# A change to a kernel

A Trainium2 kernel in raw Bass. Each change is traced through the code before it is run; then its result is given, and at the end why.

## The inputs

The reference program's inputs, by name, type and shape:

~~~text
x: float32 [6250, 32]
src: int32 [200000]
dst: int32 [200000]
edge_attr_3: float32 [200000, 3]
edge_attr_32: float32 [200000, 32]
L0_gnn_W: float32 [512, 32]
L0_gnn_b: float32 [32]
L1_gnn_w: float32 [4, 32, 32]
L1_gnn_fc_w: float32 [1, 64]
L1_gnn_fc_b: float32 [1]
L1_gnn_bias: float32 [32]
L2_gnn_W1a: float32 [32, 128]
L2_gnn_b1a: float32 [128]
L2_gnn_W2a: float32 [128, 32]
L2_gnn_b2a: float32 [32]
L2_gnn_W1b: float32 [32, 128]
L2_gnn_b1b: float32 [128]
L2_gnn_W2b: float32 [128, 32]
L2_gnn_b2b: float32 [32]
L3_gnn_lin0_w: float32 [32, 32]
L3_gnn_lin0_b: float32 [32]
L3_gnn_en1_w: float32 [128, 32]
L3_gnn_en1_b: float32 [128]
L3_gnn_en2_w: float32 [1024, 128]
L3_gnn_en2_b: float32 [1024]
L3_gnn_conv_bias: float32 [32]
L3_gnn_gru_wih: float32 [96, 32]
L3_gnn_gru_whh: float32 [96, 32]
L3_gnn_gru_bih: float32 [96]
L3_gnn_gru_bhh: float32 [96]
~~~

## The kernel

This version passes the check below. Parts that the changes do not touch are left out, as marked.

~~~python
import concourse.bass as bass
from concourse import mybir
from contextlib import ExitStack
F32 = mybir.dt.float32
I32 = mybir.dt.int32
ALU = mybir.AluOpType
ACT = mybir.ActivationFunctionType
AXX = mybir.AxisListType.X
P = 128
D = 32
ROW = 40
W_SRC, W_DST, W_SLO, W_DLO, W_A3, W_A32 = 0, 1, 2, 3, 4, 7
NY = 16
HEADS = 4
EH = 128
# ... lines 16 to 21 stand in the diff
    def __init__(self, engine, sem, base=0):
        self.engine, self.sem, self.base, self.n = engine, sem, base, 0
    def __call__(self, instruction):
        self.n += 1
        instruction.then_inc(self.sem, 1)
        self.engine.wait_ge(self.sem, self.base + self.n)
    def turn(self, i, each):
        return Steps(self.engine, self.sem, self.base + self.n + i * each)
    def skip(self, count):
        self.n += count
def shapes(n_nodes, n_edges):
    k = Kit()
# ... lines 34 to 45 left out
    k.TURNS = k.NT // body
# ... lines 47 to 56 left out
def spread(vector, parts=P):
    return vector.rearrange("(a f) -> a f", a=1).to_broadcast([parts, vector.shape[0]])
def column(vector):
    return vector.rearrange("(p a) -> p a", a=1)
def zero_psum(k, flat, banks, done):
    for b in range(banks):
        last = k.nc.tensor.matmul(flat[:, b * 512:(b + 1) * 512], k.zeros[:, 0:P], k.zeros[:, :],
                                  start=True, stop=True)
    last.then_inc(done, 1)
def layernorm_relu(k, step, x, h, big, small, squares_summed, scaled):
    v = k.nc.vector
    wide = [P, k.NB, D]
# ... lines 69 to 73 left out
    v.tensor_scalar(small[:, 1, :], small[:, 1, :], 1.0 / D, 1e-5, ALU.mult, ALU.add).then_inc(squares_summed, 1)
    step.engine.wait_ge(scaled, 1)
# ... lines 76 to 78 left out
def layernorm_root(k, act, small, squares_summed, scaled):
    act.wait_ge(squares_summed, 1)
    k.nc.scalar.activation(small[:, 1, :], small[:, 1, :], ACT.Sqrt).then_inc(scaled, 1)
def load_and_prepare(k, a):
    nc = k.nc
    with ExitStack() as ctx:
        sb = lambda n, s, d=F32: ctx.enter_context(nc.sbuf_tensor(n, s, d))
        sem = semaphores(k, ctx)
# ... lines 87 to 99 left out
        x_cleared, loaded, consts = sem("x_cleared"), sem("loaded"), sem("consts")
        pad_made, padded, turned, steps = sem("pad_made"), sem("padded"), sem("turned"), sem("prep_steps")
        squares_summed, scaled = sem("squares_summed0"), sem("scaled0")
# ... lines 103 to 105 left out
        def _(sp):
            def load(out, in_):
                sp.dma_start(out, in_).then_inc(loaded, 16)
# ... lines 109 to 161 left out
        def _(pe):
            pe.wait_ge(consts, 5)
            pe.wait_ge(loaded, 16 * n_loads[0])
# ... lines 165 to 170 left out
            flip(tp[0:D, 3, 0:D], lin_rows[:, :], k.ident[0:D, 0:D]).then_inc(turned, 1)
        @block.vector
        def _(dve):
# ... lines 174 to 177 left out
            dve.wait_ge(loaded, 16 * n_loads[0])
# ... lines 179 to 186 left out
            dve.wait_ge(turned, 1)
# ... lines 188 to 196 left out
def place_edges(k, a):
    nc = k.nc
    T1 = k.TC + 1
    with ExitStack() as ctx:
        sb = lambda n, s, d=F32: ctx.enter_context(nc.sbuf_tensor(n, s, d))
        sem = semaphores(k, ctx)
# ... lines 203 to 210 left out
        tiles = sb("tiles", [P, 2, k.NB])
        last = sb("last", [P, 2, k.NB])
# ... lines 213 to 217 left out
        sums = ctx.enter_context(nc.psum_tensor("count_sums", [P, 2, 2, P], F32))
        loaded, cleared, counted, summed = sem("keys_in"), sem("keys_cleared"), sem("counted"), sem("summed")
        steps, numbered, table, tabled = sem("place_steps"), sem("numbered"), sem("table"), sem("tabled")
        block = ctx.enter_context(nc.Block())
        @block.sync
        def _(sp):
            sp.wait_ge(cleared, 1)
            for s, name in enumerate(("src", "dst")):
                sp.dma_start(keys[:, s, 0:k.TC], a[name][0:k.TC * P].rearrange("(p t) -> p t", p=P)).then_inc(loaded, 16)
                sp.dma_start(keys[0:k.REM, s, k.TC:T1], column(a[name][k.TC * P:k.E])).then_inc(loaded, 16)
# ... lines 228 to 246 left out
        def _(dve):
# ... lines 248 to 267 left out
            for s in range(2):
# ... lines 269 to 276 left out
                wide = [P, k.BC, k.NB]
# ... lines 278 to 300 left out
def sort_edges(k, a):
    nc = k.nc
    C = 11
    turns = k.TC // (2 * C)
    assert turns * 2 * C == k.TC
    with ExitStack() as ctx:
        sb = lambda n, s, d=F32: ctx.enter_context(nc.sbuf_tensor(n, s, d))
        sem = semaphores(k, ctx)
        attr3 = sb("attr3", [P, k.TC + 1, 3])
        rows = [sb(f"rows{h}", [P, C, ROW]) for h in range(2)]
        to = [sb(f"to{h}", [P, 2, C], I32) for h in range(2)]
        loaded = sem("attr3_in")
        attr_in = [sem(f"attr32_in{h}") for h in range(2)]
        packed, free, put, cleared = sem("packed"), sem("rows_free"), sem("placed"), sem("rows_cleared")
# ... lines 315 to 373 left out
def read_sorted(k):
    nc = k.nc
    C = k.NT // Q // Q
    with ExitStack() as ctx:
        sb = lambda n, s, d=F32: ctx.enter_context(nc.sbuf_tensor(n, s, d))
        sem = semaphores(k, ctx)
# ... lines 380 to 387 left out
        used, steps, made, stored = sem("sorted_used"), sem("read_steps"), sem("harm_made"), sem("harm_stored")
        n = k.NT // C
        view = [k.edges[s].rearrange("(p t) w -> p t w", p=P) for s in range(2)]
        K = 8
# ... lines 392 to 410 left out
        def _(dve):
# ... lines 412 to 414 left out
            with dve.Fori(0, n // 2) as i:
                for h in range(2):
                    c = 2 * i + h
                    step = Steps(dve, steps, c * K)
                    at = bass.ds(c * C, C)
# ... lines 420 to 466 left out
def project_nodes(k, name, src, rhs, width, sinks, sink, finish=None, store=None):
    nc, G = k.nc, k.G
    with ExitStack() as ctx:
        sb = lambda n, s, d=F32: ctx.enter_context(nc.sbuf_tensor(f"{name}_{n}", s, d))
        pb = lambda n, s: ctx.enter_context(nc.psum_tensor(f"{name}_{n}", s, F32))
        sem = semaphores(k, ctx, f"{name}_")
        group, flat = sb("group", [P, G, D]), sb("flat", [D, G * P])
        turned_ps, product = pb("turned_ps", [D, 1024]), pb("product", [P, 512])
        copied, turned, flattened = sem("copied"), sem("turned"), sem("flattened")
        multiplied, sunk, steps, stored = sem("multiplied"), sem("sunk"), sem("steps"), sem("stored")
# ... lines 477 to 525 left out
def harmonic_table(k):
    nc, G = k.nc, k.G
    with ExitStack() as ctx:
        sb = lambda n, s, d=F32: ctx.enter_context(nc.sbuf_tensor(n, s, d))
        sem = semaphores(k, ctx)
        group, flat, wide = sb("t0_group", [P, G, D]), sb("t0_flat", [D, G * P]), sb("t0_wide", [P, 2, G, NY * D])
        turned_ps = ctx.enter_context(nc.psum_tensor("t0_turned", [D, 1024], F32))
        product = ctx.enter_context(nc.psum_tensor("t0_product", [P, 6, 512], F32))
        copied, turned, flattened = sem("t0_copied"), sem("t0_turned_s"), sem("t0_flattened")
        multiplied, taken, stored = sem("t0_multiplied"), sem("t0_taken"), sem("t0_stored")
# ... lines 536 to 577 left out
def gather(k, pool, s, c, q, free, copied, started, index, table, into, landed, before=0):
# ... lines 579 to 588 left out
        last = k.nc.scalar.activation(hot[:, u, :], k.iota[:, :], ACT.Abs, bias=k.neglo[s][:, bass.ds(c * U + u, 1)])
# ... lines 590 to 592 left out
def blocks_of(k, engine, s, c):
    return [engine.value_load(k.tile_block[0:1, s, bass.ds(c * U + (U + u), 1)], min_val=0, max_val=k.NB - 1)
            for u in range(U)]
def harmonic_layer(k):
    nc, s = k.nc, 1
    with ExitStack() as ctx:
        sb = lambda n, sh, d=F32: ctx.enter_context(nc.sbuf_tensor(n, sh, d))
        pb = lambda n, sh: ctx.enter_context(nc.psum_tensor(n, sh, F32))
        sem = semaphores(k, ctx)
        index = [sb(f"h_index{q}", [P, U], I32) for q in range(Q)]
        got = [sb(f"h_got{q}", [P, U, NY * D]) for q in range(Q)]
        harm = [sb(f"h_harm{q}", [P, U, NY]) for q in range(Q)]
        attr = [sb(f"h_attr{q}", [P, U, D]) for q in range(Q)]
        hot = [sb(f"h_hot{q}", [P, U, P]) for q in range(Q)]
        msg = [sb(f"h_msg{q}", [P, U, D]) for q in range(Q)]
        hidden = [sb(f"h_hidden{q}", [P, U * P]) for q in range(Q)]
        turned = [sb(f"h_turned{q}", [D, U * P]) for q in range(2)]
        product = [sb(f"h_product{h}", [P, U, NY * D]) for h in range(2)]
        big, small = sb("ln_big1", [P, k.NB, D]), sb("ln_small1", [P, 2, k.NB])
        sums = pb("h_sums", [P, 2048])
        turned_ps = [pb(f"h_turned_ps{h}", [D, U * P]) for h in range(2)]
        hidden_ps = [pb(f"h_hidden_ps{h}", [P, U * P]) for h in range(2)]
        free, copied, started = sem("h_free"), sem("h_copied"), sem("h_started")
        landed, base = k.landed, k.landed_base
        loaded = [sem(f"h_loaded{q}") for q in range(Q)]
        stored = [sem(f"h_stored{q}") for q in range(Q)]
        near, made, flipped, flat = sem("h_near"), sem("h_made"), sem("h_flipped"), sem("h_flat")
        hidden_done, hidden_made, multiplied, msg_made = sem("h_hid_done"), sem("h_hid_made"), sem("h_multiplied"), sem("h_msg_made")
        steps, squares_summed, scaled = sem("h_steps"), sem("squares_summed1"), sem("scaled1")
# ... lines 622 to 624 left out
        def _(sp):
            with sp.Fori(0, k.TURNS) as i:
                for q in range(Q):
# ... lines 628 to 630 left out
                    sp.dma_start(attr[q][:, :, :], rows[:, bass.ds(c * U, U), W_A32:W_A32 + D]).then_inc(loaded[q], 16)
# ... lines 632 to 637 left out
        def _(act):
            for q in range(Q):
                act.sem_inc(stored[q], 16)
            with act.Fori(0, k.TURNS) as i:
                for q in range(Q):
# ... lines 643 to 646 left out
                    nc.scalar.activation(turned[q % 2][:, :], turned_ps[q % 2][:, :], ACT.Copy).then_inc(flat, 1)
                    act.wait_ge(near, c + 1)
                    one_hot_of(k, hot[q]).then_inc(made, 1)
# ... lines 650 to 653 left out
                    act.dma_start(k.hid_dram[:, bass.ds(c * (U * P), U * P)], hidden[q][:, :]).then_inc(stored[q], 16)
            for q in range(Q):
                act.wait_ge(stored[q], 16 * (k.TURNS + 1))
            layernorm_root(k, act, small, squares_summed, scaled)
        @block.tensor
        def _(pe):
            pe.sem_inc(free, Q)
            zero_psum(k, sums, 4, steps)
            with pe.Fori(0, k.TURNS) as i:
                for q in range(Q):
                    c = i * Q + q
                    at = blocks_of(k, pe, s, c)
                    pe.wait_ge(loaded[q], 32 * i + 32)
# ... lines 667 to 669 left out
                    pe.wait_ge(flat, c + 1)
                    nc.tensor.matmul(hidden_ps[q % 2][:, :], k.en1[:, :], turned[q % 2][:, :], start=True, stop=True).then_inc(hidden_done, 1)
                    pe.wait_ge(made, c + 1)
                    pe.wait_ge(msg_made, c + 3)
# ... lines 674 to 678 left out
        def _(dve):
            v = nc.vector
            dve.sem_inc(msg_made, 2)
            with dve.Fori(0, k.TURNS) as i:
                for q in range(Q):
                    c = i * Q + q
                    dve.wait_ge(msg_made, c + 1)
                    dve.wait_ge(landed[q], i * (16 * U) + (base + 16 * U))
                    dve.wait_ge(loaded[q], 32 * i + 32)
# ... lines 688 to 691 left out
                    last.then_inc(multiplied, 1)
                    dve.wait_ge(multiplied, c + 1)
                    v.tensor_reduce(msg[q][:, :, :].rearrange("p u o -> p (u o)"),
                                    product[q % 2][:, :, :].rearrange("p u (o j) -> p (u o) j", j=NY), AXX, ALU.add).then_inc(msg_made, 1)
            dve.wait_ge(free, k.TURNS * Q + Q)
# ... lines 697 to 701 left out
def attention_tables(k):
    nc = k.nc
    with ExitStack() as ctx:
        sb = lambda n, s, d=F32: ctx.enter_context(nc.sbuf_tensor(n, s, d))
        sem = semaphores(k, ctx)
# ... lines 707 to 711 left out
        steps, ready, turned, reduced, spread_s, stored = (sem(f"at_{n}") for n in ("steps", "ready", "turned", "reduced", "spread", "stored"))
# ... lines 713 to 715 left out
        def _(dve):
# ... lines 717 to 721 left out
            v.tensor_reduce(least[:, 0:1], moved[:, :, :].rearrange("p b h -> p (b h)"), AXX, ALU.min).then_inc(ready, 1)
            dve.wait_ge(turned, 1)
            v.tensor_reduce(row[:, 0:1], ps[0:1, 0:P], AXX, ALU.min).then_inc(reduced, 1)
# ... lines 725 to 730 left out
        def _(pe):
            pe.wait_ge(ready, 1)
            nc.tensor.transpose(ps[0:1, 0:P], least[:, 0:1], k.ident[:, :]).then_inc(turned, 1)
# ... lines 734 to 741 left out
def attention_maxima(k):
    nc, s = k.nc, 0
    with ExitStack() as ctx:
        sb = lambda n, sh, d=F32: ctx.enter_context(nc.sbuf_tensor(n, sh, d))
        sem = semaphores(k, ctx)
        index = [sb(f"m_index{q}", [P, U], I32) for q in range(Q)]
        got = [sb(f"m_got{q}", [P, U, HEADS]) for q in range(Q)]
        hot = [sb(f"m_hot{q}", [P, U, P]) for q in range(Q)]
# ... lines 750 to 752 left out
        free, copied, started = sem("m_free"), sem("m_copied"), sem("m_started")
        landed, base = k.landed, k.landed_base
        near, made, diag_made, spread_s, taken, kept = (sem(f"m_{n}") for n in ("near", "made", "diag_made", "spread", "taken", "kept"))
# ... lines 756 to 762 left out
        def _(act):
            with act.Fori(0, k.TURNS) as i:
                for q in range(Q):
# ... lines 766 to 768 left out
                    act.wait_ge(near, c + 1)
                    one_hot_of(k, hot[q]).then_inc(made, 1)
        @block.tensor
        def _(pe):
            pe.sem_inc(free, Q)
            with pe.Fori(0, k.TURNS) as i:
                for q in range(Q):
                    c = i * Q + q
                    pe.wait_ge(made, c + 1)
# ... lines 778 to 784 left out
        def _(dve):
            v = nc.vector
            def keep(i, q, half):
                c = i * Q + q
                dve.wait_ge(free, c + 1 + Q)
                v.tensor_reduce(best[half][:, :], spread_ps[half][:, :, :].rearrange("p u (h e) -> p (u h) e", h=HEADS),
                                AXX, ALU.max).then_inc(taken, 1)
                at = blocks_of(k, dve, s, c)
                dve.wait_ge(taken, c + 3)
                for u in range(U):
                    to = k.most[:, bass.ds(at[u], 1), :].rearrange("p a h -> p (a h)")
                    v.tensor_tensor(to, to, best[half][:, u * HEADS:(u + 1) * HEADS], ALU.max).then_inc(kept, 1)
                    dve.wait_ge(kept, c * U + (u + 1))
            def spread_out(i, q, half):
                dve.wait_ge(landed[q], i * (16 * U) + (base + 16 * U))
                wide = [P, U * HEADS, P]
                v.tensor_tensor(diag[half][:, :, :, :].rearrange("p u h e -> p (u h) e"),
                                k.ident[:, :].unsqueeze(1).to_broadcast(wide),
                                got[q][:, :, :].rearrange("p u h -> p (u h)").unsqueeze(2).to_broadcast(wide),
                                ALU.mult).then_inc(diag_made, 1)
            dve.sem_inc(taken, 2)
            with dve.Fori(0, k.TURNS) as i:
# ... lines 807 to 812 left out
    k.landed_base += 1 * k.TURNS * 16 * U
def attention_scores(k):
    nc = k.nc
    with ExitStack() as ctx:
        steps = semaphores(k, ctx)("own_steps")
# ... lines 818 to 820 left out
        def _(dve):
            v = nc.vector
            step = Steps(dve, steps)
            wide = [P, k.NB, HEADS]
            step(v.tensor_scalar(k.own[:, :, 0:HEADS], k.scores[:, :, 0:HEADS], k.fcb[:, 0:1], None, ALU.add))
            step(v.tensor_scalar(own_t[:, :, :], k.most[:, :, :], k.least[:, 0:1], None, ALU.subtract))
            step(v.tensor_tensor(own_t[:, :, :], own_t[:, :, :], k.own[:, :, 0:HEADS], ALU.add))
            step(v.scalar_tensor_tensor(k.own[:, :, HEADS:2 * HEADS], own_t[:, :, :], 0.2, own_t[:, :, :], ALU.mult, ALU.max))
            step(v.memset(k.pooled[:, :, :], 0.0))
def attention_layer(k):
    nc, s, W = k.nc, 0, HEADS * D + HEADS
    with ExitStack() as ctx:
        sb = lambda n, sh, d=F32: ctx.enter_context(nc.sbuf_tensor(n, sh, d))
        pb = lambda n, sh: ctx.enter_context(nc.psum_tensor(n, sh, F32))
        sem = semaphores(k, ctx)
        index = [sb(f"a_index{q}", [P, U], I32) for q in range(Q)]
        got = [sb(f"a_got{q}", [P, U, D + HEADS]) for q in range(Q)]
        hot = [sb(f"a_hot{q}", [P, U, P]) for q in range(Q)]
        cold = [sb(f"a_cold{h}", [P, U, P]) for h in range(2)]
        score = sb("a_score", [P, 2, U, HEADS])
        load = [sb(f"a_load{q}", [P, U, W]) for q in range(Q)]
        turned_ps = [pb(f"a_turned_ps{h}", [P, U * P]) for h in range(2)]
        own_ps = [pb(f"a_own_ps{h}", [P, 512]) for h in range(2)]
# ... lines 844 to 850 stand in the diff
        @block.gpsimd
        def _(pool):
            with pool.Fori(0, k.TURNS) as i:
                for q in range(Q):
# ... lines 855 to 860 stand in the diff
                    act.wait_ge(free, c + 1)
                    one_hot_away(k, s, c, hot[q], near)
                    act.wait_ge(near, c + 1)
# ... lines 864 to 873 stand in the diff
                for q in range(Q):
                    c = i * Q + q
                    pe.wait_ge(made, c + 1)
                    for u in range(U):
                        last = nc.tensor.transpose(turned_ps[q % 2][:, u * P:(u + 1) * P], hot[q][:, u, :], k.ident[:, :])
                    last.then_inc(turned, 1)
                    at = blocks_of(k, pe, s, c)
                    pe.wait_ge(flat, c + 1)
                    for u in range(U):
# ... lines 883 to 922 stand in the diff
    with ExitStack() as ctx:
        sb = lambda n, s, d=F32: ctx.enter_context(nc.sbuf_tensor(n, s, d))
        sem = semaphores(k, ctx)
        share = sb("o_share", [P, k.NB, HEADS])
        group, flat = sb("o_group", [P, G, P]), sb("o_flat", [P, G * P])
        big, small = sb("ln_big2", [P, k.NB, D]), sb("ln_small2", [P, 2, k.NB])
        turned_ps = ctx.enter_context(nc.psum_tensor("o_turned", [P, 1024], F32))
        product = ctx.enter_context(nc.psum_tensor("o_product", [P, 512], F32))
        ready, turned, flattened, multiplied, steps = (sem(f"o_{n}") for n in ("ready", "turned_s", "flattened", "multiplied", "steps"))
        squares_summed, scaled = sem("squares_summed2"), sem("scaled2")
        K = G + 2
        block = ctx.enter_context(nc.Block())
        @block.vector
        def _(dve):
            v = nc.vector
            step = Steps(dve, steps)
            step(v.tensor_scalar(share[:, :, :], k.pooled[:, :, HEADS * D:HEADS * D + HEADS], 1e-30, float(HEADS), ALU.max, ALU.mult))
            step(v.reciprocal(share[:, :, :], share[:, :, :]))
            with dve.Fori(0, k.NG) as g:
                turn = step.turn(g, K)
                for j in range(G):
                    wide = [P, HEADS, D]
                    turn(v.tensor_tensor(group[:, j, :].rearrange("p (h f) -> p h f", h=HEADS),
                                         k.pooled[:, bass.ds(g * G + j, 1), 0:HEADS * D].rearrange("p a (h f) -> p (a h) f", h=HEADS),
                                         share[:, bass.ds(g * G + j, 1), :].rearrange("p a h -> p (a h)").unsqueeze(2).to_broadcast(wide), ALU.mult))
                dve.sem_inc(ready, 1)
                dve.wait_ge(multiplied, g + 1)
                x = k.X[:, bass.ds(g * G, G), :]
                turn(v.tensor_tensor(x, x, product[:, 0:G * D].rearrange("p (j f) -> p j f", f=D), ALU.add))
                turn(v.tensor_tensor(x, x, k.b1[:, :].unsqueeze(1).to_broadcast([P, G, D]), ALU.add))
                assert turn.n == K
            step.skip(K * k.NG)
            layernorm_relu(k, step, k.X, k.H, big, small, squares_summed, scaled)
        @block.tensor
        def _(pe):
            with pe.Fori(0, k.NG) as g:
# ... lines 959 to 961 left out
                last.then_inc(turned, 1)
                pe.wait_ge(flattened, g + 1)
                for j in range(G):
                    last = nc.tensor.matmul(product[:, j * D:(j + 1) * D], flat[:, j * P:(j + 1) * P], k.w1[:, :], start=True, stop=True)
                last.then_inc(multiplied, 1)
        @block.scalar
        def _(act):
            with act.Fori(0, k.NG) as g:
                act.wait_ge(turned, g + 1)
                nc.scalar.activation(flat[:, :], turned_ps[:, 0:G * P], ACT.Copy).then_inc(flattened, 1)
            layernorm_root(k, act, small, squares_summed, scaled)
def node_networks(k):
    nc, G = k.nc, k.G
    half = G * P // 2
    with ExitStack() as ctx:
        sb = lambda n, s, d=F32: ctx.enter_context(nc.sbuf_tensor(n, s, d))
        sem = semaphores(k, ctx)
        group, flat = sb("n_group", [P, G, D]), sb("n_flat", [D, G * P])
        inner = sb("n_inner", [P, 2, G * P])
        second = sb("n_second", [P, k.NB, D])
        turned_ps = ctx.enter_context(nc.psum_tensor("n_turned", [D, 1024], F32))
        inner_ps = ctx.enter_context(nc.psum_tensor("n_inner_ps", [P, 2, 2, 512], F32))
        outer_ps = ctx.enter_context(nc.psum_tensor("n_outer_ps", [P, 2, 256], F32))
        copied, turned, flattened, first_done, first_made, second_done, steps, stored = (
            sem(f"n_{n}") for n in ("copied", "turned_s", "flattened", "first_done", "first_made", "second_done", "steps", "stored"))
        block = ctx.enter_context(nc.Block())
        @block.gpsimd
        def _(pool):
            with pool.Fori(0, k.NG) as g:
                pool.wait_ge(turned, g + 1)
                nc.gpsimd.tensor_copy(group[:, :, :], k.H[:, bass.ds(g * G, G), :]).then_inc(copied, 1)
        @block.tensor
        def _(pe):
            pe.sem_inc(turned, 1)
            pe.sem_inc(steps, 2)
            with pe.Fori(0, k.NG) as g:
# ... lines 998 to 1000 left out
                last.then_inc(turned, 1)
# ... lines 1002 to 1008 left out
                pe.wait_ge(steps, 2 * g + 2)
# ... lines 1010 to 1015 left out
        def _(act):
            with act.Fori(0, k.NG) as g:
                act.wait_ge(turned, g + 2)
                nc.scalar.activation(flat[:, :], turned_ps[:, 0:G * P], ACT.Copy).then_inc(flattened, 1)
# ... lines 1020 to 1025 left out
        def _(dve):
            with dve.Fori(0, k.NG) as g:
                dve.wait_ge(second_done, g + 1)
                for n, to in enumerate((k.first, second)):
                    nc.vector.tensor_tensor(to[:, bass.ds(g * G, G), :], outer_ps[:, n, 0:G * D].rearrange("p (j f) -> p j f", f=D),
                                            k.b2out[:, n, :].unsqueeze(1).to_broadcast([P, G, D]), ALU.add).then_inc(steps, 1)
        @block.sync
        def _(sp):
            sp.wait_ge(steps, 2 * k.NG + 2)
            sp.dma_start(rows_of(k.second_table), second[:, :, :]).then_inc(stored, 16)
            sp.wait_ge(stored, 16)
def gating_layer(k):
    nc, W = k.nc, 2 * D
    with ExitStack() as ctx:
        sb = lambda n, sh, d=F32: ctx.enter_context(nc.sbuf_tensor(n, sh, d))
        sem = semaphores(k, ctx)
        index = [sb(f"g_index{q}", [P, U], I32) for q in range(Q)]
        got = [sb(f"g_got{q}", [P, U, D]) for q in range(Q)]
        attr = [sb(f"g_attr{q}", [P, U, D]) for q in range(Q)]
        hot = [sb(f"g_hot{q}", [P, U, P]) for q in range(Q)]
        load = [sb(f"g_load{q}", [P, U, W]) for q in range(Q)]
# ... lines 1047 to 1049 left out
        sums = ctx.enter_context(nc.psum_tensor("g_sums", [P, banks * 512], F32))
        free, copied, started = sem("g_free"), sem("g_copied"), sem("g_started")
        landed, base = k.landed, k.landed_base
        loaded = [sem(f"g_loaded{q}") for q in range(Q)]
        near, made, squashed, gated_s, steps = (sem(f"g_{n}") for n in ("near", "made", "squashed", "gated_s", "steps"))
        norms = [(sem(f"squares_summed{n}"), sem(f"scaled{n}")) for n in (3, 4)]
        chunks = k.TURNS * Q
        block = ctx.enter_context(nc.Block())
        @block.sync
        def _(sp):
            for s in range(2):
                rows = k.edges[s].rearrange("(p t) w -> p t w", p=P)
                with sp.Fori(0, k.TURNS) as i:
                    for q in range(Q):
                        c = i * Q + q
                        sp.wait_ge(free, c + (s * chunks + 1))
                        sp.dma_start(attr[q][:, :, :], rows[:, bass.ds(c * U, U), W_A32:W_A32 + D]).then_inc(loaded[q], 16)
# ... lines 1067 to 1073 left out
        def _(act):
            for s in range(2):
                with act.Fori(0, k.TURNS) as i:
                    for q in range(Q):
                        c = i * Q + q
                        act.wait_ge(free, c + (s * chunks + 1))
                        one_hot_away(k, s, c, hot[q], near)
                        act.wait_ge(loaded[q], i * 16 + (s * k.TURNS + 1) * 16)
                        nc.scalar.activation(load[q][:, :, 0:D], attr[q][:, :, :], ACT.Sigmoid).then_inc(squashed, 1)
                        act.wait_ge(near, c + (s * chunks + 1))
                        one_hot_of(k, hot[q]).then_inc(made, 1)
            for squares_summed, scaled in norms:
                layernorm_root(k, act, small, squares_summed, scaled)
        @block.tensor
        def _(pe):
            pe.sem_inc(free, Q)
            zero_psum(k, sums, banks, steps)
            for s in range(2):
                with pe.Fori(0, k.TURNS) as i:
                    for q in range(Q):
                        c = i * Q + q
                        at = blocks_of(k, pe, s, c)
                        pe.wait_ge(made, c + (s * chunks + 1))
                        pe.wait_ge(gated_s, c + (s * chunks + 1))
                        for u in range(U):
                            last = nc.tensor.matmul(sums[:, bass.ds(at[u] * W, W)], hot[q][:, u, :], load[q][:, u, :],
                                                    start=False, stop=True, skip_group_check=True)
                        last.then_inc(free, 1)
        @block.vector
        def _(dve):
            v = nc.vector
            for s in range(2):
                with dve.Fori(0, k.TURNS) as i:
                    for q in range(Q):
                        c = i * Q + q
                        dve.wait_ge(landed[q], i * (16 * U) + (base + (s * k.TURNS + 1) * 16 * U))
                        dve.wait_ge(squashed, c + (s * chunks + 1))
                        v.tensor_tensor(load[q][:, :, D:W], load[q][:, :, 0:D], got[q][:, :, :], ALU.mult).then_inc(gated_s, 1)
            dve.wait_ge(free, 2 * chunks + Q)
            step = Steps(dve, steps, 1)
            total = sums[:, 0:k.NB * W].rearrange("p (b t f) -> p b t f", t=2, f=D)
            step(v.tensor_scalar(quotient[:, :, :], total[:, :, 0, :], 1e-7, None, ALU.add))
            step(v.reciprocal(quotient[:, :, :], quotient[:, :, :]))
            step(v.tensor_tensor(quotient[:, :, :], quotient[:, :, :], total[:, :, 1, :], ALU.mult))
# ... lines 1118 to 1120 left out
            step(v.tensor_tensor(k.X[:, :, :], k.X[:, :, :], gated[:, :, :], ALU.add))
            layernorm_relu(k, step, k.X, k.H, big, small, *norms[1])
    k.landed_base += 2 * k.TURNS * 16 * U
def edge_conditioned_layer(k, out):
    nc, s, G = k.nc, 1, k.G
    chunks, tiles = k.TURNS * Q, k.TURNS * Q * U
    W = 2 * D
    with ExitStack() as ctx:
        sb = lambda n, sh, d=F32: ctx.enter_context(nc.sbuf_tensor(n, sh, d))
        sem = semaphores(k, ctx)
        index = [sb(f"e_index{q}", [P, U], I32) for q in range(Q)]
        got = [sb(f"e_got{q}", [P, U, W]) for q in range(Q)]
# ... lines 1133 to 1139 stand in the diff
        gates, fresh = sb("e_gates", [P, G, 4 * D]), sb("e_fresh", [P, G, D])
        edge_w = [ctx.enter_context(nc.psum_tensor(f"e_w{h}", [P, D * D], F32)) for h in range(2)]
        sums = ctx.enter_context(nc.psum_tensor("e_sums", [P, 2048], F32))
# ... lines 1143 to 1149 stand in the diff
        passed = sem("e_passed")
        cleared, cleared_ps = sem("e_cleared"), sem("e_cleared_ps")
        RK = 7
        block = ctx.enter_context(nc.Block())
        n_out = out.shape[0]
        @block.sync
        def _(sp):
            with sp.Fori(0, STEPS) as r:
                sp.wait_ge(t_taken, (r + 1) * (k.NG + 1))
                sp.dma_start(rows_of(k.round_table), table[:, :, :]).then_inc(t_stored, 16)
                with sp.Fori(0, k.TURNS) as i:
                    for q in range(Q):
                        c = i * Q + q
                        sp.wait_ge(free, r * (chunks + 1) + c + 2)
                        sp.dma_start(hidden[q][:, :, :].rearrange("p u e -> p (u e)"),
                                     k.hid_dram[:, bass.ds(c * (U * P), U * P)]).then_inc(loaded[q], 16)
            sp.wait_ge(cleared, 2)
# ... lines 1167 to 1170 left out
        def _(pool):
            g_ = nc.gpsimd
            with pool.Fori(0, STEPS) as r:
                pool.wait_ge(free, r * (chunks + 1) + Q)
                pool.sem_inc(passed, 1)
                g_.memset(hot[Q - 1][:, :, :], 0.0).then_inc(blank, 1)
                with pool.Fori(0, k.NG) as g:
# ... lines 1178 to 1180 left out
                    g_.tensor_copy(group[:, :, :], k.H[:, bass.ds(g * G, G), :]).then_inc(t_copied, 1)
                pool.wait_ge(t_stored, r * 16 + 16)
                pool.sem_inc(passed, 1)
                with pool.Fori(0, k.TURNS) as i:
                    for q in range(Q):
                        c = i * Q + q
                        pool.wait_ge(free, r * (chunks + 1) + c + 2)
                        g_.tensor_copy(index[q][:, :], k.other[s][:, bass.ds(c * U, U)]).then_inc(copied, 1)
                        pool.wait_ge(copied, r * chunks + c + 1)
                        pool.sem_inc(started, 1)
                        for u in range(U):
                            g_.indirect_dma_start(got[q][:, u, :], None, k.round_table,
                                                  bass.IndirectOffsetOnAxis(ap=index[q][:, u:u + 1], axis=0)).then_inc(landed[q], 16)
        @block.scalar
# ... lines 1195 to 1200 stand in the diff
                    act.wait_ge(t_turned, n + 2)
                    a_.activation(flat[:, :], edge_w[0][0:D, 0:G * P], ACT.Copy).then_inc(t_flat, 1)
                with act.Fori(0, k.TURNS) as i:
                    for q in range(Q):
                        c = i * Q + q
                        act.wait_ge(free, r * (chunks + 1) + c + 2)
# ... lines 1207 to 1212 stand in the diff
                    a_.activation(both_flat[:, :], edge_w[0][0:W, 0:G * P], ACT.Copy).then_inc(r_flat, 1)
                    act.wait_ge(r_gated, n + 1)
                    a_.activation(gates[:, :, 0:2 * D], gates[:, :, 0:2 * D], ACT.Sigmoid).then_inc(r_squashed, 1)
                    act.wait_ge(r_fresh, n + 1)
                    a_.activation(fresh[:, :, :], fresh[:, :, :], ACT.Tanh).then_inc(r_tanh, 1)
        @block.tensor
# ... lines 1219 to 1227 stand in the diff
                with pe.Fori(0, k.NG) as g:
                    n = r * k.NG + g
                    pe.wait_ge(t_copied, n + 1)
                    for j in range(G):
                        last = t_.transpose(edge_w[0][0:D, j * P:(j + 1) * P], group[:, j, :], k.ident[:, :])
                    last.then_inc(t_turned, 1)
                    pe.wait_ge(t_flat, n + 1)
                    pe.wait_ge(t_taken, r * (k.NG + 1) + g + 1)
                    for j in range(G):
                        last = t_.matmul(edge_w[1][:, j * D:(j + 1) * D], flat[:, j * P:(j + 1) * P], k.en2_b[:, :], start=True, stop=True)
                    last.then_inc(t_done, 1)
                zero_psum(k, sums, 4, cleared_ps)
                pe.wait_ge(blank, r + 1)
                pe.wait_ge(t_taken, (r + 1) * (k.NG + 1))
                pe.sem_inc(passed, 1)
                with pe.Fori(0, k.TURNS) as i:
                    for q in range(Q):
                        c = i * Q + q
                        before = (q - 1) % Q
                        at = [pe.value_load(k.tile_block[0:1, s, bass.ds(c * U + u, 1)], min_val=0, max_val=k.NB - 1) for u in range(U)]
                        pe.wait_ge(loaded[q], (r * k.TURNS + i) * 16 + 16)
# ... lines 1249 to 1267 stand in the diff
                    n = r * k.NG + g
                    pe.wait_ge(r_ready, n + 1)
                    pe.sem_inc(passed, 1)
                    for j in range(G):
                        last = t_.transpose(edge_w[0][0:W, j * P:(j + 1) * P], both[:, j, :], k.ident[:, :])
                    last.then_inc(r_turned, 1)
                    pe.wait_ge(r_flat, n + 1)
                    for j in range(G):
                        last = t_.matmul(edge_w[1][:, j * P:(j + 1) * P], both_flat[:, j * P:(j + 1) * P], k.rgru[:, :], start=True, stop=True)
                    last.then_inc(r_done, 1)
# ... lines 1278 to 1287 stand in the diff
                dve.sem_inc(t_taken, 1)
                with dve.Fori(0, k.NG) as g:
                    n = r * k.NG + g
                    at = bass.ds(g * G, G)
                    dve.wait_ge(t_done, n + 1)
                    v.tensor_copy(table[:, at, D:W], edge_w[1][:, 0:G * D].rearrange("p (j f) -> p j f", f=D))
                    v.tensor_copy(table[:, at, 0:D], k.H[:, at, :]).then_inc(t_taken, 1)
                with dve.Fori(0, k.TURNS) as i:
# ... lines 1296 to 1312 stand in the diff
                    n = r * k.NG + g
                    step = Steps(dve, r_steps, n * RK + 1)
                    at = bass.ds(g * G, G)
                    wide = [P, G, D]
                    z = both[:, :, 0:D]
                    total = sums[:, bass.ds(g * (G * D), G * D)].rearrange("p (j f) -> p j f", f=D)
                    step(v.tensor_tensor(z, total, k.conv_b[:, :].unsqueeze(1).to_broadcast(wide), ALU.add))
                    step(v.tensor_scalar(z, z, 0.0, None, ALU.max))
                    v.tensor_copy(both[:, :, D:W], k.H[:, at, :]).then_inc(r_ready, 1)
                    dve.wait_ge(r_done, n + 1)
                    v.tensor_tensor(gates[:, :, :], edge_w[1][:, 0:G * P].rearrange("p (j f) -> p j f", f=P),
                                    k.gate_b[:, :].unsqueeze(1).to_broadcast([P, G, P]), ALU.add).then_inc(r_gated, 1)
                    dve.wait_ge(r_squashed, n + 1)
                    reset, update = gates[:, :, 0:D], gates[:, :, D:2 * D]
                    step(v.tensor_tensor(fresh[:, :, :], reset, gates[:, :, 3 * D:4 * D], ALU.mult))
# ... lines 1328 to 1330 left out
                    step(v.tensor_tensor(z, both[:, :, D:W], fresh[:, :, :], ALU.subtract))
                    step(v.tensor_tensor(z, z, update, ALU.mult))
                    step(v.tensor_tensor(k.H[:, at, :], z, fresh[:, :, :], ALU.add))
                    assert step.n == RK
            v.tensor_tensor(k.X[:, :, :], k.X[:, :, :], k.H[:, :, :], ALU.add).then_inc(cleared, 1)
def build(nc, a, out):
# ... lines 1337 to 1348 left out
    with ExitStack() as ctx:
        sb = lambda n, s, d=F32: ctx.enter_context(nc.sbuf_tensor(n, s, d))
# ... lines 1351 to 1362 left out
        k.landed = [ctx.enter_context(nc.semaphore(f"landed{q}")) for q in range(Q)]
# ... lines 1364 to 1377 left out
        with ExitStack() as inner:
            k.scores, k.most, k.own, k.pooled = (
                inner.enter_context(nc.sbuf_tensor(n, [P, k.NB, w], F32))
# ... lines 1381 to 1409 left out
~~~

## The check

Each version is built for the chip and then run in the instruction-level simulator with its race detector on. The run must end, and the outputs must be finite and agree with the reference within bounds. A version can fail by a data race, a semaphore race, a deadlock, NaN or inf, wrong values, a read of memory that it has not written, or a refusal by the build. The simulator fills memory that was never written with NaN and refuses most reads of bytes that still belong to an earlier tile.

## Change 1, to the kernel above

~~~diff
--- before.py
+++ after.py
@@ -16,6 +16,7 @@
 STEPS = 6
 U = 4
 Q = 4
+AI = 6
 class Kit:
     pass
 class Steps:
@@ -844,7 +845,8 @@
         sums = [pb(f"a_sums{h}", [P, U, 256]) for h in range(2)]
         free, copied, started = sem("a_free"), sem("a_copied"), sem("a_started")
         landed, base = k.landed, k.landed_base
-        near, made, turned, flat, owned, steps = (sem(f"a_{n}") for n in ("near", "made", "turned", "flat", "owned", "steps"))
+        near, made, turned, flat, owned, steps, summed = (
+            sem(f"a_{n}") for n in ("near", "made", "turned", "flat", "owned", "steps", "summed"))
         scored, powered, loaded, added = (sem(f"a_{n}") for n in ("scored", "powered", "loaded", "added"))
         K = 4
         block = ctx.enter_context(nc.Block())
@@ -855,6 +857,9 @@
                     gather(k, pool, s, i * Q + q, q, free, copied, started, index, k.near_table, got, landed)
         @block.scalar
         def _(act):
+            def power(i, q):
+                act.wait_ge(scored, i * Q + (q + 1))
+                nc.scalar.activation(load[q][:, :, HEADS * D:W], score[:, q % 2, :, :], ACT.Exp).then_inc(powered, 1)
             with act.Fori(0, k.TURNS) as i:
                 for q in range(Q):
                     c = i * Q + q
@@ -864,10 +869,17 @@
                     one_hot_of(k, hot[q]).then_inc(made, 1)
                     act.wait_ge(turned, c + 1)
                     nc.scalar.activation(cold[q % 2][:, :, :].rearrange("p u e -> p (u e)"), turned_ps[q % 2][:, :], ACT.Copy).then_inc(flat, 1)
-                    act.wait_ge(scored, c + 1)
-                    nc.scalar.activation(load[q][:, :, HEADS * D:W], score[:, q % 2, :, :], ACT.Exp).then_inc(powered, 1)
+                    if q >= 1:
+                        power(i, q - 1)
+                power(i, Q - 1)
         @block.tensor
         def _(pe):
+            def sum_up(i, q):
+                pe.wait_ge(loaded, i * Q + (q + 1))
+                pe.wait_ge(added, i * Q + (q + 1))
+                for u in range(U):
+                    last = nc.tensor.matmul(sums[q % 2][:, u, 0:W], hot[q][:, u, :], load[q][:, u, :], start=True, stop=True)
+                last.then_inc(free, 1)
             pe.sem_inc(free, Q)
             pe.sem_inc(added, 2)
             with pe.Fori(0, k.TURNS) as i:
@@ -883,40 +895,51 @@
                         last = nc.tensor.matmul(own_ps[q % 2][:, u * 2 * HEADS:(u + 1) * 2 * HEADS], cold[q % 2][:, u, :],
                                                 k.own[:, bass.ds(at[u], 1), :].rearrange("p a h -> p (a h)"), start=True, stop=True)
                     last.then_inc(owned, 1)
-                    pe.wait_ge(loaded, c + 1)
-                    pe.wait_ge(added, c + 1)
-                    for u in range(U):
-                        last = nc.tensor.matmul(sums[q % 2][:, u, 0:W], hot[q][:, u, :], load[q][:, u, :], start=True, stop=True)
-                    last.then_inc(free, 1)
+                    if q >= 1:
+                        sum_up(i, q - 1)
+                sum_up(i, Q - 1)
         @block.vector
         def _(dve):
             v = nc.vector
+            def rate(i, q):
+                c = i * Q + q
+                step = Steps(dve, steps, c * K)
+                dve.wait_ge(landed[q], i * (16 * U) + (base + 16 * U))
+                dve.wait_ge(owned, c + 1)
+                own = own_ps[q % 2][:, 0:U * 2 * HEADS].rearrange("p (u t h) -> p u t h", t=2, h=HEADS)
+                z = score[:, q % 2, :, :]
+                step(v.tensor_tensor(z, got[q][:, :, D:D + HEADS], own[:, :, 0, :], ALU.add))
+                step(v.scalar_tensor_tensor(z, z, 0.2, z, ALU.mult, ALU.max))
+                step(v.tensor_tensor(z, z, own[:, :, 1, :], ALU.subtract))
+                step(v.tensor_scalar(z, z, 0.0, None, ALU.min))
+                dve.sem_inc(scored, 1)
+            def weigh(i, q):
+                dve.wait_ge(powered, i * Q + (q + 1))
+                for u in range(U):
+                    wide = [P, HEADS, D]
+                    last = v.tensor_tensor(load[q][:, u, 0:HEADS * D].rearrange("p (h f) -> p h f", h=HEADS),
+                                           got[q][:, u, 0:D].unsqueeze(1).to_broadcast(wide),
+                                           load[q][:, u, HEADS * D:W].unsqueeze(2).to_broadcast(wide), ALU.mult)
+                last.then_inc(loaded, 1)
+            def add(i, q):
+                c = i * Q + q
+                step = Steps(dve, summed, c * U)
+                at = blocks_of(k, dve, s, c)
+                dve.wait_ge(free, c + 1 + Q)
+                for u in range(U):
+                    to = k.pooled[:, bass.ds(at[u], 1), :].rearrange("p a w -> p (a w)")
+                    step(v.tensor_tensor(to, to, sums[q % 2][:, u, 0:W], ALU.add))
+                dve.sem_inc(added, 1)
             with dve.Fori(0, k.TURNS) as i:
                 for q in range(Q):
-                    c = i * Q + q
-                    step = Steps(dve, steps, c * (K + U))
-                    dve.wait_ge(landed[q], i * (16 * U) + (base + 16 * U))
-                    dve.wait_ge(owned, c + 1)
-                    own = own_ps[q % 2][:, 0:U * 2 * HEADS].rearrange("p (u t h) -> p u t h", t=2, h=HEADS)
-                    z = score[:, q % 2, :, :]
-                    step(v.tensor_tensor(z, got[q][:, :, D:D + HEADS], own[:, :, 0, :], ALU.add))
-                    step(v.scalar_tensor_tensor(z, z, 0.2, z, ALU.mult, ALU.max))
-                    step(v.tensor_tensor(z, z, own[:, :, 1, :], ALU.subtract))
-                    step(v.tensor_scalar(z, z, 0.0, None, ALU.min))
-                    dve.sem_inc(scored, 1)
-                    dve.wait_ge(powered, c + 1)
-                    for u in range(U):
-                        wide = [P, HEADS, D]
-                        last = v.tensor_tensor(load[q][:, u, 0:HEADS * D].rearrange("p (h f) -> p h f", h=HEADS),
-                                               got[q][:, u, 0:D].unsqueeze(1).to_broadcast(wide),
-                                               load[q][:, u, HEADS * D:W].unsqueeze(2).to_broadcast(wide), ALU.mult)
-                    last.then_inc(loaded, 1)
-                    at = blocks_of(k, dve, s, c)
-                    dve.wait_ge(free, c + 1 + Q)
-                    for u in range(U):
-                        to = k.pooled[:, bass.ds(at[u], 1), :].rearrange("p a w -> p (a w)")
-                        step(v.tensor_tensor(to, to, sums[q % 2][:, u, 0:W], ALU.add))
-                    dve.sem_inc(added, 1)
+                    rate(i, q)
+                    if q >= 1:
+                        weigh(i, q - 1)
+                    if q >= 2:
+                        add(i, q - 2)
+                weigh(i, Q - 1)
+                add(i, Q - 2)
+                add(i, Q - 1)
     k.landed_base += 1 * k.TURNS * 16 * U
 def attention_output(k):
     nc, G = k.nc, k.G
@@ -1133,7 +1156,7 @@
         hidden = [sb(f"e_hidden{q}", [P, U, P]) for q in range(Q)]
         hot = [sb(f"e_hot{q}", [P, U, P]) for q in range(Q)]
         msg = [sb(f"e_msg{q}", [P, U, D]) for q in range(Q)]
-        product = [sb(f"e_product{h}", [P, 2, D * D]) for h in range(2)]
+        product = [sb(f"e_product{h}", [P, U, D, D + 1]) for h in range(2)]
         table = sb("e_table", [P, k.NB, W])
         group, flat = sb("e_group", [P, G, D]), sb("e_flat", [D, G * P])
         both, both_flat = sb("e_both", [P, G, W]), sb("e_both_flat", [W, G * P])
@@ -1143,7 +1166,8 @@
         free, copied, started = sem("e_free"), sem("e_copied"), sem("e_started")
         landed, base = k.landed_last, 0
         loaded = [sem(f"e_loaded{q}") for q in range(Q)]
-        near, made, w_made, multiplied, msg_made, blank = (sem(f"e_{n}") for n in ("near", "made", "w_made", "multiplied", "msg_made", "blank"))
+        near, made, joined, w_made, multiplied, scaled, msg_made, blank = (
+            sem(f"e_{n}") for n in ("near", "made", "joined", "w_made", "multiplied", "scaled", "msg_made", "blank"))
         t_copied, t_turned, t_flat, t_done, t_taken, t_stored = (sem(f"et_{n}") for n in ("copied", "turned", "flat", "done", "taken", "stored"))
         r_ready, r_turned, r_flat, r_done, r_gated, r_squashed, r_fresh, r_tanh, r_steps = (
             sem(f"er_{n}") for n in ("ready", "turned", "flat", "done", "gated", "squashed", "fresh", "tanh", "steps"))
@@ -1195,6 +1219,8 @@
         def _(act):
             a_ = nc.scalar
             act.sem_inc(made, 1)
+            act.sem_inc(joined, 1)
+            act.sem_inc(scaled, 2)
             with act.Fori(0, STEPS) as r:
                 with act.Fori(0, k.NG) as g:
                     n = r * k.NG + g
@@ -1207,6 +1233,15 @@
                         one_hot_away(k, s, c, hot[q], near)
                         act.wait_ge(near, r * chunks + c + 1)
                         one_hot_of(k, hot[q]).then_inc(made, 1)
+                        act.wait_ge(landed[q], (r * k.TURNS + i) * (16 * U) + (base + 16 * U))
+                        act.wait_ge(msg_made, r * (tiles + 1) + c * U + 1)
+                        a_.activation(product[q % 2][:, :, :, D], got[q][:, :, D:W], ACT.Copy).then_inc(joined, 1)
+                        for u in range(U):
+                            act.wait_ge(w_made, r * tiles + c * U + (u + 1))
+                            w = edge_w[u % 2][:, :].rearrange("p (o i) -> p o i", i=D)
+                            for m in range(D - AI, D):
+                                last = a_.activation(product[q % 2][:, u, :, m], w[:, :, m], ACT.Copy, scale=got[q][:, u, m:m + 1])
+                            last.then_inc(scaled, 1)
                 with act.Fori(0, k.NG) as g:
                     n = r * k.NG + g
                     act.wait_ge(r_turned, n + 1)
@@ -1219,9 +1254,8 @@
         def _(pe):
             t_ = nc.tensor
             def add_up(q, u, block_no):
-                to = sums[:, bass.ds(block_no * D, D)]
-                t_.matmul(to, hot[q][:, u, :], msg[q][:, u, :], start=False, stop=True, skip_group_check=True)
-                return t_.matmul(to, hot[q][:, u, :], got[q][:, u, D:W], start=False, stop=True, skip_group_check=True)
+                return t_.matmul(sums[:, bass.ds(block_no * D, D)], hot[q][:, u, :], msg[q][:, u, :],
+                                 start=False, stop=True, skip_group_check=True)
             pe.sem_inc(free, Q)
             pe.sem_inc(t_turned, 1)
             with pe.Fori(0, STEPS) as r:
@@ -1249,19 +1283,20 @@
                         for u in range(U):
                             t = r * tiles + c * U + u
                             pe.wait_ge(multiplied, t + 1)
+                            pe.wait_ge(scaled, t + 1)
                             for m in range(2):
                                 last = t_.matmul(edge_w[u % 2][:, m * 512:(m + 1) * 512], hidden[q][:, u, :],
                                                  k.w2[:, m * 512:(m + 1) * 512], start=True, stop=True)
                             last.then_inc(w_made, 1)
                             if u == 0:
                                 pe.wait_ge(made, r * chunks + c + 1)
-                                pe.wait_ge(msg_made, r * (2 * chunks) + c * 2 + 2)
+                            pe.wait_ge(msg_made, r * (tiles + 1) + c * U + (u + 2))
                             last = add_up(before, u, at[u])
                         last.then_inc(free, 1)
                 at = [pe.value_load(k.tile_block[0:1, s, bass.ds(chunks * U + u, 1)], min_val=0, max_val=k.NB - 1) for u in range(U)]
                 pe.wait_ge(made, (r + 1) * chunks + 1)
-                pe.wait_ge(msg_made, (r + 1) * (2 * chunks) + 2)
                 for u in range(U):
+                    pe.wait_ge(msg_made, (r + 1) * (tiles + 1) + (u + 1))
                     last = add_up(Q - 1, u, at[u])
                 last.then_inc(free, 1)
                 with pe.Fori(0, k.NG) as g:
@@ -1278,10 +1313,11 @@
         @block.vector
         def _(dve):
             v = nc.vector
-            for q in range(Q - 1, Q):
-                v.memset(got[q][:, :, :], 0.0).then_inc(cleared, 1)
-                v.memset(msg[q][:, :, :], 0.0).then_inc(msg_made, 1)
-            dve.sem_inc(msg_made, 1)
+            def sum_up(q, u):
+                v.tensor_reduce(msg[q][:, u, :], product[q % 2][:, u, :, :], AXX, ALU.add).then_inc(msg_made, 1)
+            v.memset(product[1][:, U - 1, :, :], 0.0).then_inc(cleared, 1)
+            dve.wait_ge(cleared, 1)
+            v.memset(msg[Q - 1][:, :, :], 0.0).then_inc(msg_made, U)
             dve.sem_inc(multiplied, 2)
             dve.sem_inc(r_steps, 1)
             with dve.Fori(0, STEPS) as r:
@@ -1296,17 +1332,25 @@
                     for q in range(Q):
                         c = i * Q + q
                         dve.wait_ge(landed[q], (r * k.TURNS + i) * (16 * U) + (base + 16 * U))
-                        for pair in range(U // 2):
-                            dve.wait_ge(msg_made, r * (2 * chunks) + c * 2 + (pair + 1))
-                            for u in (2 * pair, 2 * pair + 1):
-                                t = r * tiles + c * U + u
-                                dve.wait_ge(w_made, t + 1)
-                                v.tensor_tensor(product[pair][:, u % 2, :].rearrange("p (o i) -> p o i", i=D),
-                                                edge_w[u % 2][:, :].rearrange("p (o i) -> p o i", i=D),
-                                                got[q][:, u, 0:D].unsqueeze(1).to_broadcast([P, D, D]), ALU.mult).then_inc(multiplied, 1)
-                            dve.wait_ge(multiplied, r * tiles + c * U + (2 * pair + 4))
-                            v.tensor_reduce(msg[q][:, 2 * pair:2 * pair + 2, :].rearrange("p u o -> p (u o)"),
-                                            product[pair][:, :, :].rearrange("p u (o i) -> p (u o) i", i=D), AXX, ALU.add).then_inc(msg_made, 1)
+                        dve.wait_ge(msg_made, r * (tiles + 1) + c * U + 1)
+                        for u in range(U):
+                            t = r * tiles + c * U + u
+                            dve.wait_ge(w_made, t + 1)
+                            v.tensor_tensor(product[q % 2][:, u, :, 0:D - AI],
+                                            edge_w[u % 2][:, :].rearrange("p (o i) -> p o i", i=D)[:, :, 0:D - AI],
+                                            got[q][:, u, 0:D - AI].unsqueeze(1).to_broadcast([P, D, D - AI]), ALU.mult).then_inc(multiplied, 1)
+                            dve.wait_ge(multiplied, t + 2)
+                            dve.wait_ge(scaled, t + 2)
+                            if u == 0:
+                                dve.wait_ge(joined, r * chunks + c + 1)
+                                sum_up((q - 1) % Q, U - 1)
+                            else:
+                                if u == 1:
+                                    dve.wait_ge(joined, r * chunks + c + 2)
+                                sum_up(q, u - 1)
+                dve.wait_ge(multiplied, (r + 1) * tiles + 2)
+                dve.wait_ge(scaled, (r + 1) * tiles + 2)
+                sum_up(Q - 1, U - 1)
                 dve.wait_ge(free, (r + 1) * (chunks + 1) + Q)
                 dve.sem_inc(passed, 1)
                 with dve.Fori(0, k.NG) as g:
~~~

### Trace

1. Hunks in order.
- `AI = 6`: new constant; VectorE takes columns 0:26, ScalarE 26:32.
- `attention_layer`: new semaphore `summed`.
- ScalarE `power(i, q)` is delayed one chunk (`scored`, `powered`, `score`, `load`).
- TensorE `sum_up(i, q)` is delayed one chunk (`loaded`, `added`, `free`, `sums`).
- VectorE is split into `rate`, `weigh`, `add`; `steps` base `c * K`, `summed` base `c * U`.
- `edge_conditioned_layer`: `product` becomes `[P, U, D, D + 1]`; new semaphores `joined`, `scaled`.
- ScalarE: seeds `joined` 1, `scaled` 2; copies `got[q][:, :, D:W]` into column D; reads PSUM `edge_w[u % 2]` after `w_made`.
- TensorE: second `add_up` matmul removed; waits on `scaled`; per-tile `msg_made` waits.
- VectorE: new memsets, narrower multiply on `edge_w[u % 2]`, per-tile `sum_up` delayed one tile.

2. Attention counts: does any wait hang? Turn 0, TensorE order: T0, own0, T1, own1, sum0, T2, own2, sum1, T3, own3, sum2, sum3. ScalarE: hot0, copy0, hot1, copy1, pow0, hot2, copy2, pow1, hot3, copy3, pow2, pow3. VectorE: rate0, rate1, weigh0, rate2, weigh1, add0, rate3, weigh2, add1, weigh3, add2, add3.
`added` is seeded 2: sum0 and sum1 pass at once, sum2 needs 3 (add0), and add0 needs `free >= 5` (sum0). sum3 needs `loaded >= 4` (weigh3) and `added >= 4` (add1). add3 needs `free >= 8`, given by sum3. hot4 needs `free >= 5`. No cycle forms. `steps` gains 4 per `rate` and `summed` 4 per `add`, both in chunk order, so the bases agree.

3. Attention buffer reuse. Can rate2 overwrite `score[:, 0]` before pow0 reads it? rate2 follows weigh0, which waits `powered >= 1`; rate4 follows weigh3 with `powered >= 4`. Closed by those waits.
Can own2 overwrite `own_ps[0]` under rate0? own2 is issued after sum0's `loaded >= 1`, weigh0, which follows the stepped rate0. own4 follows sum3's wait on weigh3. Ordered.
Can copy2 overwrite `cold[0]` under own0? copy2 follows pow0, which waits `scored >= 1`, behind rate0's `owned >= 1`. copy4 follows pow3. Ordered.
T2 into `turned_ps[0]` follows `pe.wait_ge(flat, 2)`. `sums[0]` for sum2 is guarded by `added >= 3`. pow(c) writes `load[q]` after `act.wait_ge(free, c + 1)`. PSUM shapes do not change here. The attention part holds.

4. Edge layer seeds. The memset of `product[1][:, U - 1]` raises `cleared` to 1, and the final add raises it to 2, matching `sp.wait_ge(cleared, 2)`. The `got[3]` memset is removed together with its reader, the second matmul. `msg[3]` is zeroed with `msg_made` = 4. ScalarE's write to `product[1]` at c=1 waits `msg_made >= 5`, the first reduce, which read the zeroed slot. That read is covered.

5. `msg_made` counts. Each round adds `tiles + 1` reduces. Round 0: the reduce in tile t gives 5+t and writes tile t-1. TensorE at chunk c, slot u needs tile 4(c-1)+u, reduced at t = 4c-3+u, count 4c+u+2. The wait is `c * U + (u + 2)`: equal. The tail needs tile tiles-4+u, count tiles+u+2; the wait `(tiles + 1) + (u + 1)` is equal, and u=3 meets the final `sum_up` at tiles+5. At c=0, u=3 TensorE waits 5, the rewrite of `msg[3][:, 3]` at t=0, so it reads after that write.
Writes to `product[q % 2]` at c=2 wait for 9, the reduce in t=4 of tile 3, the last reader of `product[0]`. Exact.
`multiplied >= t + 2` and `scaled >= t + 2` cover tile t-1 with seed 2. `joined >= c + 2` at u=1 covers this chunk's column D with seed 1.
Possible cycle: ScalarE joined(c) needs the reduce in t=4c-4, which needs scaled of tile 4c-5, issued earlier. No hang.

6. `got[q]` reuse. The gather waits `free >= c + 2`, with seed 4: the adds made in chunk c-3. Their u=3 wait is 4(c-3)+5, the reduce of the last tile of chunk c-4, which itself waits on `multiplied`, `scaled` and `joined`. All readers of `got[q]` are finished by then.

7. PSUM geometry of `edge_w`. Each is `[P, D * D]` fp32: 1024 columns, 4 KiB, two banks; with `sums` at 4 banks the total is 8. The view `"p (o i) -> p o i"` with i=32 puts o=0..15 in the first bank and o=16..31 in the second. Both new readers take all 32 values of o on all 128 partitions:
- VectorE: `edge_w[u % 2]...[:, :, 0:D - AI]`, after `dve.wait_ge(w_made, t + 1)`.
- ScalarE: `w[:, :, m]` for m=26..31, after `act.wait_ge(w_made, r * tiles + c * U + (u + 1))`, the same value t+1.
So both touch both banks in all four quadrants.

8. Does anything order these two reads? Tile t=0: TensorE raises `w_made` to 1. VectorE has waited `landed[0]`, `msg_made >= 1` and `w_made >= 1`, then multiplies. ScalarE has waited `landed[0]`, `msg_made >= 1` and `w_made >= 1`, then issues six activations. ScalarE has no wait on `multiplied`. VectorE's `scaled` wait comes after the multiply and asks for t+2 = 2, the seed; at t=1 it asks for 3, tile 0's scaling, again after its own multiply. Middle tile t=9: ScalarE's `msg_made >= 9` concerns tile 3, and VectorE's previous wait `scaled >= 10` concerns tile 7. Neither covers tile 9. The last tile is the same. One increment releases both engines onto the same banks.
The Trainium skill, "PSUM — Partial Sum Buffer", states that any two different engines on one bank and quadrant at once raise a collision, a ScalarE read with a VectorE read included, and also when the columns are disjoint. The split 0:26 against 26:32 therefore does not separate them. This is an unordered PSUM bank conflict, present on every tile from t=0 of round 0.

9. TensorE against these readers. The matmul for tile t waits `multiplied >= t + 1` and `scaled >= t + 1`, tile t-2, the previous user of that tensor. The r-phase transposes follow the tail wait on the final `sum_up`, itself behind both counts. Closed.

10. Operands and space. ScalarE reads PSUM in fp32 and writes SBUF with a step of 33 elements; the Trainium skill, "ScalarE: Activation LUTs", lists a per-partition pointer as a valid scale. How the builder treats `ACT.Copy` with a pointer scale and strided output is not printed. The reduce over 33 columns gives the sum of products plus the `got[..., D:W]` term, replacing the removed matmul. ScalarE and VectorE write disjoint elements of `product`. `product` grows from 2 × 8192 to 2 × 16896 bytes, 17408 more per partition; the total cannot be formed since `k.NB` is left out.

11. Weighing. Attention counts and buffers close, and the edge-layer semaphore counts agree. A build refusal over space or the scaled Copy is possible but rests on unseen lines. The fault that follows from the printed code is step 8: ScalarE and VectorE read the same two banks of `edge_w[u % 2]`, released by the same `w_made` value with no order between them, on every schedule. The forecast is a data race in the form of a PSUM bank conflict, at the first tile of `edge_conditioned_layer`.

Verdict before the run: it fails with a data race (chance of passing: 27 in 100).

### Result

The version failed with a data race.

~~~text
PsumBankConflict: PSUM bank conflict (core 0): DVE READ(e_w0) and the earlier Activation READ(e_w0) both use PSUM bank 0, partitions 0-31, and nothing orders them: the earlier instruction is Activation instruction #13060 and engine DVE is only synchronized with Activation instructions through #13053.
Prior Instruction I-6937 : ACT Activation wait:S[e_w_made]>=R[Activation_tmp_6934] out=[dt.float32@e_product0_set+26:[[4224, 128], [33, 32]]] in=[dt.float32@e_w0_set+26:[[1024, 128], [32, 32]], 0, dt.float32@e_got0_set+26:[[256, 128], [1, 1]], 0] func=ActivationFunctionType.Copy 
Current Instruction I-8076 : DVE TensorTensor wait:S[e_w_made]>=R[DVE_tmp_8073] out=[dt.float32@e_product0_set:[[4224, 128], [33, 32], [1, 26]]] in=[dt.float32@e_w0_set:[[1024, 128], [32, 32], [1, 26]], dt.float32@e_got0_set:[[256, 128], [0, 32], [1, 26]]] op=AluOpType.mult  update:S[e_multiplied]++1
~~~

## Trying a fix

Step 8 found this. The message's DVE multiply I-8076 reads `e_w0` in bank 0, partitions 0-31, unordered with Activation #13060 (I-6937), whose wait is on `w_made`; DVE is synchronized only through #13053. A repair can put one read after the other's completion on every tile; `multiplied` already counts VectorE's reads.

~~~diff
--- before.py
+++ after.py
@@ -1238,5 +1238,5 @@
                         a_.activation(product[q % 2][:, :, :, D], got[q][:, :, D:W], ACT.Copy).then_inc(joined, 1)
                         for u in range(U):
-                            act.wait_ge(w_made, r * tiles + c * U + (u + 1))
+                            act.wait_ge(multiplied, r * tiles + c * U + (u + 3))
                             w = edge_w[u % 2][:, :].rearrange("p (o i) -> p o i", i=D)
                             for m in range(D - AI, D):
~~~

With seed 2, the multiply of tile t raises `multiplied` to t+3, so ScalarE reads after it and, through VectorE's own wait, after the matmul. The next multiply on those banks follows TensorE's wait for this tile's `scaled`. VectorE needs only tile t-1's scaling, after its multiply, so no cycle forms. Space is unchanged. The remaining risk is a second fault later in the edge layer; the counts traced there agree, so a pass is likely. Chance of passing: 90 in 100.

The patched version passed the check.

The run confirms that making ScalarE wait for the tile's own `multiplied` count orders the two reads of `edge_w`; the patched version was not run on a chip. The patch cures the fault and keeps the split at `AI`. It gives up any overlap of the two engines' reads within one tile, while ScalarE's copies of tile t can still overlap the multiply of tile t+1.

## Why change 1 failed

The rule is in the Trainium skill, "PSUM — Partial Sum Buffer": two engines may not use one bank and quadrant at once, read against read and disjoint columns included. Before the change VectorE alone read `edge_w` in the tile loop, ordered against TensorE by `w_made` and `multiplied`.

By that page a chip raises `PSUM_COLLISION` and colliding readers mostly get wrong data when the accesses overlap; this kernel on a chip: not run.

The trace in hindsight. Step 8 decided it, on step 7's bank geometry, and both hold.

Step 10 rested on unprinted lines; the runs settle both doubts, since the build accepted the larger `product` and the scaled, strided `ACT.Copy`. The patched version leaves the `got` count of step 6 and the attention reordering of steps 2 and 3 as they were, and it passed with them.

To carry over. When work on a matmul result is split between ScalarE and VectorE, map each engine's access pattern to PSUM banks and quadrants, and where two engines share a bank and quadrant, check that something orders their accesses, reads included. Disjoint columns of one bank in one quadrant, released by the same semaphore value with no other order, can still collide.
